# A change to a kernel

A Trainium2 kernel in Tile for eight cores. Each change is traced through the code before it is run; then its result is given, and at the end why.

## The inputs

From the reference program:

~~~python
kernel_name = 'mk_adaln_d1_jaxref_r8_4649f5'
~~~

The reference program's inputs, by name, type and shape, before any split over the cores:

~~~text
L0_attn_x: bfloat16 [4, 512, 256]
L0_attn_attn_norm_w: bfloat16 [256]
L0_attn_ffn_norm_w: bfloat16 [256]
L0_attn_w_qkv: bfloat16 [768, 256]
L0_attn_w_o: bfloat16 [256, 256]
L0_attn_w_up: bfloat16 [1024, 256]
L0_attn_w_down: bfloat16 [256, 512]
L0_ffn_Wg: bfloat16 [704, 256]
L0_ffn_Wu: bfloat16 [704, 256]
L0_ffn_Wd: bfloat16 [256, 704]
L0_ffn_Wr: bfloat16 [8, 256]
L0_ffn_Ag: bfloat16 [8, 16, 256]
L0_ffn_Bg: bfloat16 [8, 704, 16]
L0_ffn_Au: bfloat16 [8, 16, 256]
L0_ffn_Bu: bfloat16 [8, 704, 16]
L0_ffn_Ad: bfloat16 [8, 16, 704]
L0_ffn_Bd: bfloat16 [8, 256, 16]
L0_c: bfloat16 [4, 256]
L0_wmod: bfloat16 [256, 1536]
~~~

## The kernel

This version passes the check below. Parts that the changes do not touch are left out, as marked.

~~~python
import ml_dtypes
import numpy as np
from concourse import mybir
from concourse.libnrt import PhysicalAddress, get_dma_mask_from_physical, logical_to_physical_core_id
BF = mybir.dt.bfloat16
F32 = mybir.dt.float32
F16 = mybir.dt.float16
ALU = mybir.AluOpType
ACT = mybir.ActivationFunctionType
AX = mybir.AxisListType
NEG = -1.0e30
EPS = 1e-5
def input_shard_spec():
    all8 = ("core_a", "core_b", "hbm")
    return {
        "L0_attn_w_o": (all8, None),
        "L0_attn_w_up": (all8, None),
        "L0_attn_w_down": (all8, None),
        "L0_ffn_Wg": (all8, None),
        "L0_ffn_Wu": (all8, None),
        "L0_ffn_Wd": (all8, None),
        "L0_ffn_Ag": (all8, None, None),
# ... lines 23 to 30 left out
def _consts():
# ... lines 32 to 44 left out
    sin = np.sin(ang) * np.where(half == 1, 1.0, -1.0)[:, None]
    pm = ((p[:, None] // 8) % 4 == np.arange(4)[None, :]).astype(np.float64)
    iota = np.tile(np.repeat(np.arange(8.0), 16), (128, 1))
    bfc = np.concatenate([ident, perm, tri, i32, pm, ones] + lm + [iota], 1).astype(ml_dtypes.bfloat16)
    return bfc, np.concatenate([cos, sin], 1).astype(np.float32)
def kernel(tc, ins, outs):
    nc = tc.nc
    V, S, G, T = nc.vector, nc.scalar, nc.gpsimd, nc.tensor
# ... lines 53 to 62 left out
    ):
        def wt(name, shape, dt=BF):
            return W.tile(shape, dt, name=name)
        def at(name, shape, dt=BF):
            return A.tile(shape, dt, name=name)
        held = []
        def pbank(i, dt=F32):
            return P.tile([128, 512 if dt == F32 else 1024], dt, name="p%d" % i, bufs=1)
        def bank(dt=F32):
            return pbank(held.pop(0), dt)
        D = nc.sync.dma_start
# ... lines 74 to 90 left out
        def shard(name, key, n, d, src=None):
            t = wt(name, [n, d])
            D(out=t[:], in_=ins[key][:, :] if src is None else src)
            return t
# ... lines 95 to 120 left out
        idh = wt("idh", [128, 128], F16)
        nwf = wt("nwf", [128, 2], F32)
        TS = [slice(0, 128), slice(128, 256)]
        h = at("h", [128, 2, 256], F32)
# ... lines 125 to 128 left out
        xh = at("xh", [128, 2, 256], F16)
        sq = at("sq", [128, 2, 256])
        rq = at("rq", [128, 2], F32)
        dq = at("dq", [128, 2, 128], F16)
        qks = at("qks", [128, 4, 256], F32)
        modrow = at("modrow", [128, 512], F32)
        W_WO, W_UP, W_DN, W_G, W_U, W_WD, W_AG, W_AU, W_AD, W_BG, W_BU, W_BD, W_N = 0, 64, 320, 448, 624, 800, 992, 1024, 1056, 1152, 1240, 1328, 1360
        FO = [0, 128, 256, 384, 512, 576]
# ... lines 137 to 139 left out
        def allw(o, n, p=slice(0, 128), r=slice(0, 8)):
            return allA[p, r, o:o + n] if o < W_WD else allB[p, r, o - W_WD:o - W_WD + n]
        def tr(pt, o, src):
            T.transpose(pt[0:src.shape[1], o:o + src.shape[0]], src, ident[0:src.shape[0], 0:src.shape[0]])
# ... lines 144 to 150 left out
        bz5 = at("bz5", [128, 2, 128])
        pm = wt("pm", [128, 4], F32)
        hm = wt("hm", [128, 4, 128], F16)
        i32x = wt("i32x", [128, 32, 16])
        zero = wt("zero", [128, 512])
        mhalf = wt("mhalf", [128, 1], F32)
# ... lines 157 to 161 left out
        GR = [slice(32 * g, 32 * g + 32) for g in range(4)]
        nm = at("nm", [128, 2, 2, 4, 4])
        dg = at("dg", [128, 2, 2, 32, 16])
        pTs = [A.tile([128, 32, 128], F16, name="pT%d" % b) for b in range(2)]
        ctxT = at("ctxT", [128, 2, 256], F16)
        x2 = at("x2", [128, 2, 256], F32)
        x2T = at("x2T", [128, 2, 256], F16)
        g2 = at("g2", [128, 512], F32)
        gmg = at("gmg", [128, 512], F32)
        modc = at("modc", [128, 4], F32)
        def wmov(o, n=32):
            return allw(o, n)
        def upw(f, kc):
            return allA[:, f, W_UP + 128 * kc:W_UP + 128 * kc + 128]
        def warm(n, rhs=None, i=6):
            pw = pbank(i)
            for _ in range(n):
                T.matmul(pw[:], lhsT=zero[:, 0:128] if rhs is None else idh[:], rhs=zero[:] if rhs is None else rhs, start=True, stop=True)
        def qk_project(c):
            pa = bank()
            for w, o in ((wqk, 0), (rotT, 256)):
                for kc in (1, 0):
                    T.matmul(pa[:, o:o + 256], lhsT=w[:, c % 2, kc, c // 2], rhs=hT[:, kc], start=kc == 1, stop=kc == 0)
            return pa
        more, F = {}, {}
        def scale(c):
            V.tensor_tensor(qkT[:, c], qks[:, c], more["prq"][:, 0:256], ALU.mult)
        def mask(c, b, E):
            src = qkT[:, c, TS[b]]
            if E is not S:
                E.tensor_tensor(mqk[:, c, b], src.unsqueeze(1).to_broadcast([128, 4, 128]), hm[:], ALU.mult)
            for j in range(4 if E is S else 0):
                S.activation(mqk[:, c, b, j], src, ACT.Copy, scale=pm[:, j:j + 1])
        def pass1(dst, b, c, ch):
            n = 32 * ch + 32
            for ps in GR:
                T.matmul(dst[ps], lhsT=qkT[ps, c, b * 128 + 32 * ch:b * 128 + 32 * ch + 32], rhs=mqk[ps, 2 + c, b, :, 0:n], start=True, stop=False, skip_group_check=True)
            d4 = dst.rearrange("p (j k) -> p j k", j=4)
            for ps in GR:
                T.matmul(d4[ps, :, n - 32:n], lhsT=ident[ps, ps], rhs=tri[ps].unsqueeze(1).to_broadcast([32, 4, 32]), start=False, stop=True, skip_group_check=True)
        smax = {}
        def scores1(b, c, part):
            x = bank()
            if part == 3:
                pass1(x[:], b, c, 3)
                smax[b, c, 3] = x[:]
            elif part == 2:
                pass1(x[:, 0:384], b, c, 2)
                pass1(x[:, 384:512], b, c, 0)
                smax[b, c, 2], smax[b, c, 0] = x[:, 0:384], x[:, 384:512]
            else:
                pass1(x[:, 0:256], b, c, 1)
                smax[b, c, 1] = x[:, 0:256]
        def rmax(b, c, ch):
            V.tensor_reduce(nm[:, b, c, :, ch], smax[b, c, ch].rearrange("p (j k) -> p j k", k=32 * ch + 32), AX.X, ALU.max, negate=True)
        def diag(b, c):
            V.tensor_tensor(dg[:, b, c], nm[:, b, c].rearrange("p j h -> p (j h)").unsqueeze(1).to_broadcast([128, 32, 16]), i32x[:], ALU.mult)
        def scores2(b, c):
            s2 = smax[b, c] = [bank() for _ in range(4)]
            for g, ps in enumerate(GR):
                T.matmul(s2[g][:], lhsT=ones[ps], rhs=dg[ps, b, c].rearrange("p q (j h) -> p j h q", j=4), start=True, stop=False, skip_group_check=True)
            for ch in range(4):
                for g, ps in enumerate(GR):
                    T.matmul(s2[g][:].rearrange("p (j h q) -> p j h q", j=4, h=4)[:, :, ch], lhsT=cbf[ps, 452 + 128 * ch:580 + 128 * ch],
                             rhs=i32[ps].unsqueeze(1).to_broadcast([32, 4, 32]), start=False, stop=False, skip_group_check=True)
            for g, ps in enumerate(GR):
                T.matmul(s2[g][:], lhsT=qkT[ps, 2 + c, TS[b]], rhs=mqk[ps, c, b], start=False, stop=True, skip_group_check=True)
        def exps(b, c, g):
            h0 = c * 16 + g * 4
            S.activation(pTs[b][:, h0:h0 + 4].rearrange("p a k -> p (a k)"), smax[b, c][g][:], ACT.Exp, scale=8 ** -0.5)
        def context_mm(b, c, cx):
            for hh in range(16 * c, 16 * c + 16):
                T.matmul(cx[:, hh * 9:hh * 9 + 9], lhsT=pTs[b][:, hh], rhs=v9[:, b, hh], start=True, stop=True)
        gab = at("gab", [128, 512], F32)
        gsg = at("gsg", [128, 512], F32)
# ... lines 237 to 241 left out
        ow = at("ow", [128, 2, 2, 128], F16)
        nid = at("nid", [128, 128])
        zT = at("zT", [128, 2, 2, 128], F16)
        zm = at("zm", [128, 2, 2, 2, 128])
# ... lines 246 to 254 left out
        def gate(j):
            s = slice(256 * j, 256 * j + 256)
            V.tensor_scalar(gsg[:, s], g2[:, s], 0.0, 0.5, ALU.is_ge, ALU.subtract)
            yield
            V.scalar_tensor_tensor(gab[:, s], gmg[:, s], 0.5, gsg[:, s], ALU.max, ALU.mult)
            yield
        class Block:
            def __init__(self, b):
                self.b, self.ts = b, TS[b]
                self.hna = at("hna%d" % b, [128, 256], F16)
                self.u8, self.v8 = self.small("u8", 8), self.small("v8", 8)
            def small(self, name, n=1, dt=F32):
                return at("%s%d" % (name, self.b), [128, n], dt)
            def cx(self, c, cx=None):
                self.cxt = getattr(self, "cxt", None)
                if self.cxt is None:
                    self.cxt = bank()
                context_mm(self.b, c, self.cxt)
            def cxa(self):
                self.cx(0)
            def cxb(self):
                self.cx(1)
            def rc(self, c=None):
                if c in (None, 0):
                    self.rcp = at("rc%d" % self.b, [128, 32, 1], F32)
                    self.cnt = at("cn%d" % self.b, [128, 256], F16)
                H = slice(0, 32) if c is None else slice(16 * c, 16 * c + 16)
                V.reciprocal(self.rcp[:, H], self.cxt[:, 0:288].rearrange("p (h d) -> p h d", d=9)[:, H, 8:9])
            def cn(self, c=None):
                H = slice(0, 32) if c is None else slice(16 * c, 16 * c + 16)
                V.tensor_tensor(self.cnt[:].rearrange("p (h d) -> p h d", d=8)[:, H], self.cxt[:, 0:288].rearrange("p (h d) -> p h d", d=9)[:, H, 0:8],
                                self.rcp[:, H].to_broadcast([128, H.stop - H.start, 8]), ALU.mult)
            def transposed(self, src, pt):
                for kc in range(2):
                    T.transpose(pt[:, kc * 128:kc * 128 + 128], src[:, kc * 128:kc * 128 + 128], idh[:])
                return pt
            def Tc(self, c=None):
                if c is None:
                    self.ptc = self.transposed(self.cnt, bank(F16))
                else:
                    if c == 0:
                        self.ptc = bank(F16)
                    T.transpose(self.ptc[:, c * 128:c * 128 + 128], self.cnt[:, c * 128:c * 128 + 128], idh[:])
            def ct(self, c=None):
                k = slice(0, 2) if c is None else slice(c, c + 1)
                V.tensor_copy(ctxT[:, k, self.ts], self.ptc[:, 0:256].rearrange("p (k t) -> p k t", k=2)[:, k])
            def wo(self, c=None):
                if c in (None, 0):
                    self.po = bank()
                for kc in range(2) if c is None else (c,):
                    T.matmul(self.po[:, 0:256], lhsT=ctxT[:, kc, self.ts], rhs=wmov(W_WO + 32 * kc), start=kc == 0, stop=kc == 1)
            def rc0(self):
                self.rc(0)
            def rc1(self):
                self.rc(1)
            def cn0(self):
                self.cn(0)
            def cn1(self):
                self.cn(1)
            def Tc0(self):
                self.Tc(0)
            def Tc1(self):
                self.Tc(1)
            def ct0(self):
                self.ct(0)
            def ct1(self):
                self.ct(1)
            def wo0(self):
                self.wo(0)
            def wo1(self):
                self.wo(1)
            def x2(self):
                V.tensor_tensor(x2[:, self.b], h[:, self.b], self.po[:, 0:256], ALU.add)
            def sq(self):
                junk = R.tile([128, 256], BF, name="junk")
                self.msq = self.small("msq")
                V.tensor_tensor_reduce(junk[:], x2[:, self.b], x2[:, self.b], 1.0 / 256, EPS, ALU.mult, ALU.add, self.msq[:])
            def pw(self):
                self.rs = self.small("par")
                G.tensor_tensor(self.rs[:], self.msq[:], mhalf[:], ALU.pow)
            def hn(self):
                V.tensor_scalar(self.hna[:], x2[:, self.b], self.rs[:], None, ALU.mult)
            def T(self):
                self.pt = self.transposed(self.hna, bank(F16))
            def xT0(self):
                V.tensor_scalar(x2T[:, 0, self.ts], self.pt[:, 0:128], nwf[:, 0:1], None, ALU.mult)
            def xT1(self):
                V.tensor_scalar(x2T[:, 1, self.ts], self.pt[:, 128:256], nwf[:, 1:2], None, ALU.mult)
            def xS0(self):
                S.activation(x2T[:, 0, self.ts], self.pt[:, 0:128], ACT.Copy, scale=nwf[:, 0:1])
            def xS1(self):
                S.activation(x2T[:, 1, self.ts], self.pt[:, 128:256], ACT.Copy, scale=nwf[:, 1:2])
            def ha(self):
                S.activation(self.hna[:], x2[:, self.b], ACT.Copy, scale=self.rs[:])
            def Ga(self):
                G.tensor_tensor(xg[:, self.b], x2[:, self.b], ga, ALU.mult)
            def Gb(self):
                G.tensor_tensor(xg[:, self.b], xg[:, self.b], x_sb[:, self.b], ALU.add)
            def U(self, f):
                pg = bank()
                for o, fo in ((0, f), (128, 4 + f)):
                    for kc in range(2):
                        T.matmul(pg[:, o:o + 128], lhsT=upw(fo, kc), rhs=x2T[:, kc, self.ts], start=kc == 0, stop=kc == 1)
                self.up = getattr(self, "up", {})
                self.up[f] = R.tile([128, 128], F32, name="slu", bufs=16), pg
            def u(self, f):
                sg, pg = self.up[f]
                S.activation(sg[:], pg[:, 0:128], ACT.Silu)
            def a(self, f):
                sg, pg = self.up[f]
                V.scalar_tensor_tensor(aT[:, f, self.ts], sg[:], 2.0 ** -6, pg[:, 128:256], ALU.mult, ALU.mult)
            def W(self):
                self.pd = bank()
                for f in range(4):
                    T.matmul(self.pd[:, 0:256], lhsT=aT[:, f, self.ts], rhs=dng[:, f] if self.b else wmov(W_DN + 32 * f), start=f == 0, stop=f == 3)
            def t(self):
                self.t3 = at("t3%d" % self.b, [128, 256], F32)
                V.scalar_tensor_tensor(self.t3[:], self.pd[:, 0:256], 64.0, ga, ALU.mult, ALU.mult)
            def x(self):
                if self.b:
                    V.scalar_tensor_tensor(x3[:, self.b], self.pd[:, 0:256], 64.0, xg[:, self.b], ALU.mult, ALU.add)
                else:
                    V.tensor_tensor(x3[:, self.b], self.t3[:], xg[:, self.b], ALU.add)
            def n(self):
                self.st = self.small("st2", 6)
                V.bn_stats(self.st[:], x3[:, self.b])
            def g(self):
                self.mv = self.small("mv2", 2)
                V.bn_aggr(self.mv[:], self.st[:])
            def p(self):
                ve, self.rs = self.small("pbv"), self.small("pbr")
                V.tensor_scalar(ve[:], self.mv[:, 1:2], EPS, None, ALU.add)
                G.tensor_tensor(self.rs[:], ve[:], mhalf[:], ALU.pow)
            def h(self):
                self.hnt = at("hnb%d" % self.b, [128, 256], F16)
                V.tensor_scalar(self.hnt[:], x3[:, self.b], self.mv[:, 0:1], self.rs[:], ALU.subtract, ALU.mult)
            def E0(self):
                self.Ev(0)
            def E1(self):
                self.Ev(1)
            def F0(self):
                self.Ea(0)
            def F1(self):
                self.Ea(1)
            def Ev(self, kc):
                V.tensor_scalar(h2T[:, kc, self.ts], self.pth[:, kc * 128:kc * 128 + 128], modc[:, 2 + kc:3 + kc], modc[:, kc:kc + 1], ALU.mult, ALU.add)
            def Ea(self, kc):
                S.activation(h2T[:, kc, self.ts], self.pth[:, kc * 128:kc * 128 + 128], ACT.Identity, scale=modc[:, 2 + kc:3 + kc], bias=modc[:, kc:kc + 1])
            def L(self):
                self.pl = bank()
                for kc in range(2):
                    T.matmul(self.pl[:, 0:8], lhsT=h2T[:, kc, self.ts], rhs=arT[:, kc, 256:264], start=kc == 0, stop=kc == 1)
            def Z(self):
                self.pz = pz = bank()
                for i in range(2):
                    for kc in range(2):
                        T.matmul(pz[:, i * 128:i * 128 + 128], lhsT=arT[:, kc, i * 128:i * 128 + 128], rhs=h2T[:, kc, self.ts], start=kc == 0, stop=kc == 1)
            def zc(self):
                S.copy(zT[:, self.b].rearrange("p a b -> p (a b)"), self.pz[:, 0:256])
            def m(self):
                self.m8 = self.small("m8", 8)
                V.max(self.m8[:], self.pl[:, 0:8])
            def i(self):
                self.ix = self.small("ix", 8, mybir.dt.uint32)
                V.max_index(self.ix[:], self.m8[:], self.pl[:, 0:8])
            def f(self):
                self.ixf = self.small("ixf", 8)
                V.tensor_copy(self.ixf[:], self.ix[:])
            def o(self):
                V.tensor_scalar(oh[:, self.b, 0], iota, self.ixf[:, 0:1], None, ALU.is_equal)
            def o1(self):
                V.tensor_scalar(oh[:, self.b, 1], iota, self.ixf[:, 1:2], None, ALU.is_equal)
            def P(self):
                self.pm1 = bank()
                T.matmul(self.pm1[:, 0:128], lhsT=oh[:, self.b, 0], rhs=ident, start=True, stop=True)
                T.matmul(self.pm1[:, 128:256], lhsT=oh[:, self.b, 1], rhs=ident, start=True, stop=False)
                T.matmul(self.pm1[:, 128:256], lhsT=oh[:, self.b, 0], rhs=nid[:], start=False, stop=True)
            def expand(self, E, src, k):
                E.tensor_tensor(zm[:, self.b, :, k], src.unsqueeze(1).to_broadcast([128, 2, 128]), zT[:, self.b], ALU.mult)
            def z0(self):
                self.expand(V, self.pm1[:, 0:128], 0)
            def z1(self):
                self.expand(V, self.pm1[:, 128:256], 1)
            def zs(self):
                self.pmk = at("pmk%d" % self.b, [128, 128])
                S.copy(self.pmk[:], self.pm1[:, 128:256])
            def zp(self):
                self.expand(G, self.pmk[:], 1)
            def ra(self):
                self.d8 = self.small("d8", 8)
                V.tensor_scalar(self.d8[:], self.m8[:], self.m8[:, 0:1], None, ALU.subtract)
            def rt(self):
                self.t8 = self.small("t8", 8)
                S.activation(self.t8[:], self.d8[:], ACT.Tanh, scale=0.5)
            def rb(self):
                V.tensor_scalar(self.u8[:], self.t8[:], -1.0, 1.0, ALU.mult, ALU.add)
            def rv(self):
                V.tensor_scalar(self.v8[:], self.t8[:], 1.0, None, ALU.add)
            def rd(self):
                V.reciprocal(self.u8[:], self.u8[:])
            def re(self):
                self.e8, self.s1 = self.small("e8", 8), self.small("s1", 2)
                V.tensor_tensor_reduce(self.e8[:], self.v8[:], self.u8[:], 1.0, 0.0, ALU.mult, ALU.add, self.s1[:, 0:1])
            def rf(self):
                V.reciprocal(self.s1[:, 1:2], self.s1[:, 0:1])
            def rg(self):
                V.tensor_scalar(self.v8[:, 0:2], self.e8[:, 0:2], self.s1[:, 1:2], None, ALU.mult)
            def rh(self):
                for k in range(2):
                    S.activation(ow[:, self.b, k], idh[:], ACT.Copy, scale=self.v8[:, k:k + 1])
            def R(self):
                self.pm2 = pm2 = bank()
                for k in range(2):
                    T.matmul(pm2[:, k * 128:k * 128 + 128], lhsT=oh[:, self.b, k], rhs=ow[:, self.b, k], start=True, stop=True)
            def rm(self):
                S.copy(mw[:, self.b].rearrange("p a b -> p (a b)"), self.pm2[:, 0:256])
            def H(self):
                self.pth = self.transposed(self.hnt, bank(F16))
        NP = [slice(0, 128)] * 5 + [slice(64, 128)]
        def moe(b):
            st, pend = {}, {}
            def base(f):
# ... lines 477 to 489 left out
                sg = R.tile([128, 128], F32, name="slu", bufs=16)
                ub = R.tile([128, 128], F32, name="upb", bufs=12)
# ... lines 492 to 495 left out
            def slot(f, k):
# ... lines 497 to 506 left out
                sk = R.tile([128, 128], F32, name="slk", bufs=16)
                pend[f, "yw"[k]] = lambda: S.activation(sk[n], gate, ACT.Silu)
                uk = R.tile([128, 128], F32, name="upk", bufs=12)
# ... lines 510 to 513 left out
            def down(f):
                first = not acc
                if first:
                    acc.append(bank())
                T.matmul(acc[0][:, 0:256], lhsT=adT[:, f], rhs=hs[:, b, f], start=first, stop=False, skip_group_check=True)
            accb = []
            def down_base(f):
                first = not accb
                if first:
                    accb.append(bank())
                T.matmul(accb[0][:, 0:256], lhsT=hb[:, b, f], rhs=allw(W_WD + 32 * f, 32), start=first, stop=False, skip_group_check=True)
            def tail_base():
                t = R.tile([128, 256], F32, name="t4")
                x4 = st["x4"] = R.tile([128, 256], F32, name="x4")
                V.tensor_tensor(t[:], accb[0][:, 0:256], gb, ALU.mult)
                yield
                G.tensor_tensor(x4[:], t[:], x3[:, b], ALU.add)
                yield
            def tail():
                pzd, pf = acc[0][:, 0:256], acc[0][:, 256:512]
                zd = R.tile([128, 2, 128], BF, name="zd")
                V.tensor_tensor(zd[:].rearrange("p a b -> p (a b)"), pzd, mw[:, b].rearrange("p a b -> p (a b)"), ALU.mult)
                yield
                for k in range(2):
                    T.matmul(pf, lhsT=zd[:, k], rhs=bdg[:], start=False, stop=k == 1, skip_group_check=True)
                yield
                V.tensor_tensor(mine[b][:], pf, st["x4"][:], ALU.add)
                yield
            return dict(B=base, S=lambda f: slot(f, 0), V=lambda f: slot(f, 1), D=down, d=down_base, tail=tail(), tailb=tail_base(), **{k: lambda f, k=k: pend[f, k]() for k in "cubqsvywghlm"})
        ET = mybir.EngineType
        with tc.manual_schedule(engines={ET.Activation, ET.DVE, ET.Pool, ET.PE}):
# ... lines 545 to 555 left out
            st = [at("stx%d" % b, [128, 6], F32) for b in range(2)]
            ve, rs, vq = (at(n, [128, 2], F32) for n in ("vex", "rsx", "vq"))
            V.tensor_scalar(sc[:], th[:], 1.0, 0.5, ALU.add, ALU.mult)
            V.bn_stats(st[0][:], x_sb[:, 0])
# ... lines 560 to 573 left out
            warm(2, None, 7)
            am, sm, aw, sw = (at(n, [128, 2], F32) for n in ("am", "sm", "aw", "sw"))
            def on(name, f, *a, **k):
                F[name] = lambda: f(*a, **k)
            def stage(f):
                F[f.__name__] = f
                return f
            on("am", S.activation, am[:], cols[:, 2:4], ACT.Copy, bias=1.0)
            on("sm", S.copy, sm[:], cols[:, 0:2])
            on("aw", V.scalar_tensor_tensor, aw[:], cols[:, 2:4], 1.0, nw[:, 0:2], ALU.add, ALU.mult)
            on("sw", V.tensor_tensor, sw[:], cols[:, 0:2], nw[:, 0:2], ALU.mult)
            for b in range(2):
                on("xh%d" % b, V.tensor_scalar, xh[:, b], x_sb[:, b], mv[b][:, 0:1], rs[:, b:b + 1], ALU.subtract, ALU.mult)
            def w_transposes(e):
                pq = more["wt", e] = bank(BF)
                for kc in range(2):
                    for w in range(2):
                        o = kc * 256 + w * 128
                        T.transpose(pq[:, o:o + 128], qkv_n[:, e + 2 * w, kc * 128:kc * 128 + 128], ident)
            def w_rotated(e):
                pr = more["wr", e] = bank()
                for kc in range(2):
                    for w in range(2):
                        o = kc * 256 + w * 128
                        T.matmul(pr[:, o:o + 128], lhsT=qkv_n[:, e + 2 * w, kc * 128:kc * 128 + 128], rhs=perm, start=True, stop=True)
            def w_copy(E, dst, key, e):
                (E.copy if E is S else E.tensor_copy)(dst[:, e].rearrange("p k w n -> p (k w n)"), more[key, e][:, 0:512])
            for e in range(2):
                on("wt%d" % e, w_transposes, e)
                on("wr%d" % e, w_rotated, e)
                for n, E in (("s", S), ("v", V)):
                    on("wc%d%s" % (e, n), w_copy, E, wqk, "wt", e)
                    on("wd%d%s" % (e, n), w_copy, E, rotT, "wr", e)
            px = {}
            def x_transpose(b, kc):
                if kc not in px:
                    px[kc] = bank(F16)
                T.transpose(px[kc][:, b * 128:b * 128 + 128], xh[:, b, kc * 128:kc * 128 + 128], idh[:])
            def squares(kc):
                S.activation(sq[:, kc], px[kc][:, 0:256], ACT.Square, scale=am[:, kc:kc + 1], bias=sm[:, kc:kc + 1])
            def hidden(kc):
                V.tensor_scalar(hT[:, kc], px[kc][:, 0:256], aw[:, kc:kc + 1], sw[:, kc:kc + 1], ALU.mult, ALU.add)
            for kc in range(2):
                for b in range(2):
                    on("px%d%d" % (b, kc), x_transpose, b, kc)
                on("sq%d" % kc, squares, kc)
                on("hT%d" % kc, hidden, kc)
            on("hm", G.tensor_copy, hm[:], cbf[:, 320:324].unsqueeze(2).to_broadcast([128, 4, 128]))
            on("i32x", G.tensor_copy, i32x[:], i32.unsqueeze(2).to_broadcast([128, 32, 16]))
            on("pm", G.tensor_copy, pm[:], cbf[:, 320:324])
            for k in range(2):
                on("shb%d" % k, G.tensor_copy, shb[:, k], shi[:, k:k + 1].to_broadcast([128, 128]))
            @stage
            def pAu():
                more["pA"] = bank(BF)
                for kc in range(2):
                    ks = slice(kc * 128, kc * 128 + 128)
                    tr(more["pA"], W_UP + 128 * kc, up_n[:, ks])
                    tr(more["pA"], W_G + 88 * kc, wg_n[:, ks])
                    tr(more["pA"], W_U + 88 * kc, wu_n[:, ks])
            @stage
            def pAw():
                for kc in range(2):
                    tr(more["pA"], W_WO + 32 * kc, wo_n[:, kc * 128:kc * 128 + 128])
                for f in range(4):
                    tr(more["pA"], W_DN + 32 * f, dn_n[:, f * 128:f * 128 + 128])
            F["pAc"] = lambda: S.copy(partA[:], more["pA"][:, 0:W_WD])
            @stage
            def pB():
                pB = more["pB"] = bank(BF)
                for f in range(6):
                    tr(pB, W_WD - 800 + 32 * f, wd_n[:, FO[f]:FO[f] + 128])
                    tr(pB, W_AD - 800 + 16 * f, ad_n[:, FO[f]:FO[f] + 128])
                for kc in range(2):
                    ks = slice(kc * 128, kc * 128 + 128)
                    tr(pB, W_AG - 800 + 16 * kc, ag_n[:, ks])
                    tr(pB, W_AU - 800 + 16 * kc, au_n[:, ks])
                for key, o in (("Bg", W_BG), ("Bu", W_BU), ("Bd", W_BD)):
                    tr(pB, o - 800, lo_n[key][:].rearrange("p e r -> p (e r)"))
            @stage
            def pBc():
                S.copy(partB[:, 0:W_BG - W_WD], more["pB"][:, 0:W_BG - W_WD])
                S.activation(partB[:, W_BG - W_WD:W_N - W_WD], more["pB"][:, W_BG - W_WD:W_N - W_WD], ACT.Copy, scale=2.0)
            @stage
            def ccA():
                more["gather"] = tc.collective(replica_groups=[list(range(8))], shared_outs=[allA[:], allB[:]], sems=2)
                cc = more["cc"] = more["gather"].__enter__()
                cc.remote_dma_broadcast_einops(allA[:], partA[:], remote_sem=cc.sems[0], repeat="R p f -> S p R f")
            @stage
            def ccB():
                cc = more["cc"]
                cc.remote_dma_broadcast_einops(allB[:], partB[:], remote_sem=cc.sems[1], repeat="R p f -> S p R f")
            @stage
            def ccW():
                cc = more["cc"]
                cc.wait_inc(cc.sems[0], 16, acquire=[allA[:]])
                cc.wait_inc(cc.sems[1], 16, acquire=[allB[:]])
                more["gather"].__exit__(None, None, None)
            @stage
            def pms():
                more["pms"] = bank()
                for b in range(2):
                    for kc in range(2):
                        T.matmul(more["pms"][:, b:b + 1], lhsT=sq[:, kc, TS[b]], rhs=mcol[:], start=kc == 0, stop=kc == 1)
            F["vq"] = lambda: V.tensor_scalar(vq[:], more["pms"][:, 0:2], EPS, None, ALU.add)
            on("rq", G.tensor_tensor, rq[:], vq[:], mhalf[:].to_broadcast([128, 2]), ALU.pow)
            for b in range(2):
                on("dq%d" % b, V.tensor_scalar, dq[:, b], idh[:], rq[:, b:b + 1], None, ALU.mult)
            @stage
            def prq():
                more["prq"] = bank()
                T.matmul(more["prq"][:, 0:256], lhsT=oneh[:], rhs=dq[:].rearrange("p b t -> p (b t)"), start=True, stop=True)
            def project(c):
                more["qp", c] = qk_project(c)
            def rope(c):
                t12 = more["t12", c] = R.tile([128, 2, 256], F32, name="t12", bufs=4)
                V.tensor_tensor(t12[:].rearrange("p w (b t) -> p w b t", b=2), more["qp", c][:].rearrange("p (w b t) -> p w b t", w=2, b=2),
                                cf[:].rearrange("p (w t) -> p w t", w=2).unsqueeze(2).to_broadcast([128, 2, 2, 128]), ALU.mult)
            for c in range(4):
                on("qp%d" % c, project, c)
                on("ro%d" % c, rope, c)
                F["ra%d" % c] = lambda c=c: G.tensor_tensor(qks[:, c], more["t12", c][:, 0], more["t12", c][:, 1], ALU.add)
                on("sc%d" % c, scale, c)
                for b in range(2):
                    on("mk%d%d" % (c, b), mask, c, b, S if c < 2 and (b == 0) else G)
                    on("mv%d%d" % (c, b), mask, c, b, V)
            @stage
            def pvt():
                more["pvt"] = bank(BF)
                for kc in range(2):
                    for c in range(2):
                        T.transpose(more["pvt"][:, kc * 256 + c * 128:kc * 256 + c * 128 + 128], qkv_n[:, 4 + c, kc * 128:kc * 128 + 128], ident)
            F["wvc"] = lambda: S.copy(wv[:].rearrange("p k n -> p (k n)"), more["pvt"][:, 0:512])
            @stage
            def pv():
                more["pv"] = bank()
                for b in range(2):
                    for kc in range(2):
                        T.matmul(more["pv"][:, 256 * b:256 * b + 256], lhsT=hT[:, kc, TS[b]], rhs=wv[:, kc], start=kc == 0, stop=kc == 1)
            for b in range(2):
                F["v9%d" % b] = lambda b=b: S.activation(v9[:, b, :, 0:8], more["pv"][:, 256 * b:256 * b + 256].rearrange("p (h d) -> p h d", d=8), ACT.Copy, scale=rq[:, b:b + 1])
            @stage
            def pmod():
                more["pmod"] = bank()
                for o in (256, 0):
                    for i in range(2):
                        T.matmul(more["pmod"][:, o:o + 256], lhsT=shb[:, i], rhs=wmod[:, i, o:o + 256], start=i == 0, stop=i == 1)
            F["mo1"] = lambda: S.activation(modrow[:, 256:512], more["pmod"][:, 256:512], ACT.Copy, bias=1.0)
            F["mo0"] = lambda: S.copy(modrow[:, 0:256], more["pmod"][:, 0:256])
            for b in range(2):
                on("hm%d" % b, G.tensor_tensor, h[:, b], xh[:, b], modrow[:, 256:512], ALU.mult)
                on("ha%d" % b, G.tensor_tensor, h[:, b], h[:, b], modrow[:, 0:256], ALU.add)
                for c in range(2):
                    for n in (3, 2, 1):
                        on("s1%d%d%d" % (b, c, n), scores1, b, c, n)
                    for n in range(4):
                        on("rx%d%d%d" % (b, c, n), rmax, b, c, n)
                        on("ex%d%d%d" % (b, c, n), exps, b, c, n)
                    on("di%d%d" % (b, c), diag, b, c)
                    on("s2%d%d" % (b, c), scores2, b, c)
            on("jk", S.activation, jk2[:], pTs[1][0:1, 31, 127:128], ACT.Silu)
            on("scx", G.tensor_tensor, sc[:], sc[:], shi[:], ALU.subtract)
            for k in range(2):
                on("shb%d" % (2 + k), G.tensor_copy, shb[:, 2 + k], sc[:, k:k + 1].to_broadcast([128, 128]))
            on("nwf", G.tensor_copy, nwf[:], nw[:, 2:4])
            on("nid", G.tensor_scalar, nid[:], ident, -1.0, None, ALU.mult)
            for n, o in (("g", W_AG), ("u", W_AU)):
                for kc in range(2):
                    p = 0 if n == "g" else 128
                    on("ar%s%d" % (n, kc), G.tensor_copy, arT[:, kc, p:p + 128].rearrange("p (r f) -> p r f", r=8), allw(o + 16 * kc, 16))
            on("adt", G.tensor_copy, adT[:].rearrange("p f (r e) -> p r f e", r=8), allw(W_AD, 96).rearrange("p r (f e) -> p r f e", f=6))
            @stage
            def dma():
                for kc in range(2):
                    D(out=gT[:, kc].rearrange("p (r f) -> p r f", r=8), in_=allw(W_G + 88 * kc, 88))
                    D(out=uT[:, kc].rearrange("p (r f) -> p r f", r=8), in_=allw(W_U + 88 * kc, 88))
                for dst, o in ((bgT, W_BG), (buT, W_BU)):
                    D(out=dst[:].rearrange("p (r f) -> p r f", r=8), in_=allw(o, 88))
                for i, (o, ob) in enumerate(((W_G, W_BG), (W_U, W_BU))):
                    D(out=gu5[:, :, 64 * i:64 * i + 64], in_=allA[:, 7, o:o + 176].rearrange("p (k f) -> p k f", k=2)[:, :, 24:88])
                    D(out=bz5[:, i, 64 * i:64 * i + 64], in_=allB[:, 7, ob - W_WD + 24:ob - W_WD + 88])
            blocks = [Block(0), Block(1)]
            def pg():
                more["pg"] = pg = bank()
                for j, o in enumerate((512, 1280)):
                    for i in range(4):
                        T.matmul(pg[:, 256 * j:256 * j + 256], lhsT=shb[:, i], rhs=wmod[:, i % 2, o:o + 256], start=i == 0, stop=i == 3)
            def pga():
                S.copy(g2[:], more["pg"][:])
            def pgb():
                S.activation(gmg[:], more["pg"][:], ACT.Abs, scale=2.0)
            def mc():
                more["mc"] = mc = bank()
                for j, n in enumerate((3, 4)):
                    for kc in range(2):
                        for i in range(2):
                            T.matmul(mc[:, 2 * j + kc:2 * j + kc + 1], lhsT=wmod[:, i, n * 256 + kc * 128:n * 256 + kc * 128 + 128],
                                     rhs=shi[:, i:i + 1], start=i == 0, stop=i == 1)
                for kc in range(2):
                    T.matmul(mc[:, 8 + 8 * kc:16 + 8 * kc], lhsT=wr_n[:, kc * 128:kc * 128 + 128], rhs=ident[:, 0:8], start=True, stop=True)
            def mca():
                mc = more["mc"]
                S.copy(modc[:, 0:2], mc[:, 0:2])
                S.activation(modc[:, 2:4], mc[:, 2:4], ACT.Copy, bias=1.0)
                S.copy(arT[:, :, 256:264], mc[:, 8:24].rearrange("p (k e) -> p k e", k=2))
            def dn(f):
                G.tensor_tensor(dng[:, f].rearrange("p (r n) -> p r n", r=8), wmov(W_DN + 32 * f), ga.rearrange("p (r n) -> p r n", r=8), ALU.mult)
            def bd():
                G.tensor_tensor(bdg[:].rearrange("p (r n) -> p r n", r=8), wmov(W_BD), gb.rearrange("p (r n) -> p r n", r=8), ALU.mult)
            singles = dict(F, bd=bd, dn0=lambda: dn(0), dn1=lambda: dn(1), dn2=lambda: dn(2), dn3=lambda: dn(3), pg=pg, pga=pga, pgb=pgb, mc=mc, mca=mca)
            script = """
                am sm xh0 aw sw xh1 wt0@0 wr0@1 px00@5 px01@6 px10 px11 wt1@2 wr1@3 wc0s wd0v sq0 hT1 sq1 hT0 wc1s wd1s hm i32x pm shb0 shb1 pAu@7 qp0@5 pms@4 vq rq
                qp2@6 ro0 ra0 ro2 ra2 dq0 dq1 pvt@0 wvc qp3@3 pAw pAc prq@4 pv@1 v90 v91 ro3 ra3 qp1@5 pB@2 pBc ccA sc0 sc2 mv20 sc3 mk30 mv30 s1003@0 s1002@1 s1001@2
                pmod@7 mk00 mv00 mo1 mo0 ro1 ra1 ccB mk21 mv21 mk31 mv31 mk01 mv01 rx003 rx002 sc1 mk10 mv10 rx000 rx001 di00 s1013@7 s1012@6 s1011@5 s200@3,0,1,2
                rx013 rx012 rx010 rx011 di01 ex000 ex001 ex002 ex003 s1103@3 s201@4,7,6,5 s1102@0 s1101@1 rx103 rx102 rx100 rx101 di10 ex010 ex011 ex012 ex013 mk11
                mv11 hm0 ha0 hm1 ha1 ccW s1113@4 s1112@7 s1111@6 s210@2,3,0,1 rx113 rx112 rx110 rx111 di11 ex100 ex101 ex102 ex103 cxa.0@5 cxb.0 s211@2,4,7,6 ex110
                ex111 ex112 ex113 jk scx shb2 shb3 nwf arg0 arg1 aru0 aru1 dma nid adt rc.0 cn.0 Tc.0@3 ct.0 wo.0@0 cxa.1@1 x2.0 sq.0 pw.0 rc0.1 cn0.1 Tc0.1@3 ct0.1
                cxb.1 rc1.1 pg@2 pga pgb cn1.1 hn.0 ha.0 k0 Tc1.1 T.0@7 ct1.1 xT0.0 xT1.0 xS0.0 xS1.0 wo0.1@5 wo1.1 U0.0@4 U1.0@3 u0.0 x2.1 k0 U2.0@0 u1.0 a0.0 sq.1
                pw.1 U3.0@1 u2.0 Ga.0 Gb.0 a1.0 u3.0 a2.0 a3.0 W.0@6 k1 mc@7 mca t.0 x.0 hn.1 ha.1 n.0 T.1@5 g.0 p.0 xT0.1 xT1.1 xS0.1 xS1.1 k1 dn0 dn1 dn2 dn3 bd
                Ga.1 Gb.1 h.0 U0.1@2 u0.1 U1.1@4 u1.1 H.0@5 a0.1 U2.1@3 u2.1 E0.0 E1.0 F0.0 F1.0 U3.1@0 u3.1 L.0@5 Z.0@6 zc.0 a1.1 m.0 a2.1 i.0 a3.1 f.0 B50@1 c50 u50
                W.1@7 o.0 B00@2 c00 u00 x.1 o1.0 P.0@5 B10@4 c10 u10 z0.0 z1.0 zs.0 zp.0 b50 q50 b00 q00 B20@3 c20 u20 n.1 b10 q10 g.1 B30@0 c30 u30 b20 q20 p.1 S50
                y50 S00 y00 ra.0 s50 g50 l50 rt.0 S10 y10 s00 g00 l00 V50 w50 h.1 b30 q30 S20 y20 s10 g10 l10 V00 w00 H.1@7 v50 h50 m50 rb.0 rv.0 D50@6 B40@1 c40 u40
                S30 y30 v00 h00 m00 s20 g20 l20 V10 w10 E0.1 E1.1 F0.1 F1.1 b40 q40 L.1@7 Z.1@5 zc.1 D00 v10 h10 m10 s30 g30 l30 V20 w20 S40 y40 rd.0 re.0 m.1 D10 i.1
                v20 h20 m20 s40 g40 l40 V30 w30 f.1 B51@2 c51 u51 o.1 o1.1 V40 w40 P.1@7 D20 b51 q51 v30 h30 m30 B01@4 c01 u01 z0.1 z1.1 zs.1 zp.1 v40 h40 m40 D30 b01
                q01 rf.0 rg.0 ra.1 B11@3 c11 u11 rt.1 S51 y51 D40 d50@5 d00 d10 d20 d30 d40 j0 j0 b11 q11 rb.1 rv.1 rh.0 s51 g51 l51 S01 y01 B21@0 c21 u21 R.0@1 rm.0
                i0 b21 q21 rd.1 re.1 V51 w51 s01 g01 l01 S11 y11 B31@7 c31 u31 i0 b31 q31 v51 h51 m51 V01 w01 s11 g11 l11 S21 y21 D51@5 i0 rf.1 rg.1 v01 h01 m01 B41@1
                c41 u41 b41 q41 V11 w11 s21 g21 l21 S31 y31 D01 rh.1 v11 h11 m11 V21 w21 s31 g31 l31 S41 y41 D11 R.1@2 rm.1 v21 h21 m21 V31 w31 s41 g41 l41 D21 v31
                h31 m31 V41 w41 d51@6 d01 d11 d21 d31 d41 j1 j1 D31 v41 h41 m41 D41 i1 i1 i1"""
            ms = [moe(0), moe(1)]
            gates = [gate(0), gate(1)]
            warmers = [(1, pTs[0][:, 12:16].rearrange("p a k -> p (a k)")), (3, pTs[1][:, 28:32].rearrange("p a k -> p (a k)")),
                       (5, aT[:, 3, TS[0]].unsqueeze(1).to_broadcast([128, 4, 128])),
                       (2, x2T[:, 1, TS[0]].unsqueeze(1).to_broadcast([128, 4, 128]))]
            for w in script.split():
                w, _, i = w.partition("@")
                held[:] = [int(n) for n in i.split(",")] if i else []
                if w in singles:
                    singles[w]()
                elif "." in w:
                    name, b = w.split(".")
                    if name[-1].isdigit() and name[0] in "Uua":
                        getattr(blocks[int(b)], name[0])(int(name[1]))
                    else:
                        getattr(blocks[int(b)], name)()
                elif w[0] == "k":
                    next(gates[int(w[1])])
                elif w[0] == "W":
                    n, rhs = warmers[int(w[1])]
                    warm(n, rhs, held.pop(0))
                elif w[0] == "j":
                    next(ms[int(w[1])]["tailb"])
                elif w[0] == "i":
                    next(ms[int(w[1])]["tail"])
                else:
                    ms[int(w[2])][w[0]](int(w[1]))
        dst = out[:, :, :].rearrange("b (h k p) d -> p (b h) k d", h=2, k=2)
        def chip(arm):
            first = arm.logical - arm.logical % 8
            return [logical_to_physical_core_id(first + r, arm.node_id_4, trn_type="TRN2") for r in range(8)]
        with tc.collective(replica_groups=[list(range(8))], shared_outs=[land[:]], sems=2) as cc:
            for b in range(2):
                for arm in tc.SwitchCoreId([mybir.EngineType.Pool, mybir.EngineType.SP]):
                    rank, phys = arm.logical % 8, chip(arm)
                    if rank:
                        pa = PhysicalAddress.from_phys(phys[0], node_id=arm.node_id_4)
                        cc.remote_dma(land[:, b, rank - 1, :], mine[b][:], remote_sem=cc.sems[b], pid=pa.pnc, routing_id=pa.rid,
                                      dma_engine_mask=get_dma_mask_from_physical(phys[rank], phys[0]))
                    else:
                        if b == 0:
                            cc.wait_entry_barrier(synchronizes=[land[:, 0]])
                        nc.sync.dma_start(out=dst[:, 0, b, :], in_=mine[b][:])
                        n = sum(bin(get_dma_mask_from_physical(phys[r], phys[0])).count("1") for r in range(1, 8))
                        cc.wait_inc(cc.sems[b], n, acquire=[land[:, b]])
                        nc.sync.dma_start(out=dst[:, 1:8, b, :], in_=land[:, b])
~~~

## The check

Each version is built for the chip and then run in the instruction-level simulator with its race detector on. The run must end, and the outputs must be finite and agree with the reference within bounds. A version can fail by a data race, a semaphore race, a deadlock, NaN or inf, wrong values, a read of memory that it has not written, or a refusal by the build. The simulator fills memory that was never written with NaN and refuses most reads of bytes that still belong to an earlier tile. Tile gives a tile its slot at its first write; tiles of one tag take their slots in the order in which the code first writes them, while other ready work may be reordered; a deadlock over slots is found when the kernel is built.

## Change 1, to the kernel above

~~~diff
--- before.py
+++ after.py
@@ -782,26 +782,24 @@
                 G.tensor_tensor(bdg[:].rearrange("p (r n) -> p r n", r=8), wmov(W_BD), gb.rearrange("p (r n) -> p r n", r=8), ALU.mult)
             singles = dict(F, bd=bd, dn0=lambda: dn(0), dn1=lambda: dn(1), dn2=lambda: dn(2), dn3=lambda: dn(3), pg=pg, pga=pga, pgb=pgb, mc=mc, mca=mca)
             script = """
-                am sm xh0 aw sw xh1 wt0@0 wr0@1 px00@5 px01@6 px10 px11 wt1@2 wr1@3 wc0s wd0v sq0 hT1 sq1 hT0 wc1s wd1s hm i32x pm shb0 shb1 pAu@7 qp0@5 pms@4 vq rq
-                qp2@6 ro0 ra0 ro2 ra2 dq0 dq1 pvt@0 wvc qp3@3 pAw pAc prq@4 pv@1 v90 v91 ro3 ra3 qp1@5 pB@2 pBc ccA sc0 sc2 mv20 sc3 mk30 mv30 s1003@0 s1002@1 s1001@2
-                pmod@7 mk00 mv00 mo1 mo0 ro1 ra1 ccB mk21 mv21 mk31 mv31 mk01 mv01 rx003 rx002 sc1 mk10 mv10 rx000 rx001 di00 s1013@7 s1012@6 s1011@5 s200@3,0,1,2
-                rx013 rx012 rx010 rx011 di01 ex000 ex001 ex002 ex003 s1103@3 s201@4,7,6,5 s1102@0 s1101@1 rx103 rx102 rx100 rx101 di10 ex010 ex011 ex012 ex013 mk11
-                mv11 hm0 ha0 hm1 ha1 ccW s1113@4 s1112@7 s1111@6 s210@2,3,0,1 rx113 rx112 rx110 rx111 di11 ex100 ex101 ex102 ex103 cxa.0@5 cxb.0 s211@2,4,7,6 ex110
-                ex111 ex112 ex113 jk scx shb2 shb3 nwf arg0 arg1 aru0 aru1 dma nid adt rc.0 cn.0 Tc.0@3 ct.0 wo.0@0 cxa.1@1 x2.0 sq.0 pw.0 rc0.1 cn0.1 Tc0.1@3 ct0.1
-                cxb.1 rc1.1 pg@2 pga pgb cn1.1 hn.0 ha.0 k0 Tc1.1 T.0@7 ct1.1 xT0.0 xT1.0 xS0.0 xS1.0 wo0.1@5 wo1.1 U0.0@4 U1.0@3 u0.0 x2.1 k0 U2.0@0 u1.0 a0.0 sq.1
-                pw.1 U3.0@1 u2.0 Ga.0 Gb.0 a1.0 u3.0 a2.0 a3.0 W.0@6 k1 mc@7 mca t.0 x.0 hn.1 ha.1 n.0 T.1@5 g.0 p.0 xT0.1 xT1.1 xS0.1 xS1.1 k1 dn0 dn1 dn2 dn3 bd
-                Ga.1 Gb.1 h.0 U0.1@2 u0.1 U1.1@4 u1.1 H.0@5 a0.1 U2.1@3 u2.1 E0.0 E1.0 F0.0 F1.0 U3.1@0 u3.1 L.0@5 Z.0@6 zc.0 a1.1 m.0 a2.1 i.0 a3.1 f.0 B50@1 c50 u50
-                W.1@7 o.0 B00@2 c00 u00 x.1 o1.0 P.0@5 B10@4 c10 u10 z0.0 z1.0 zs.0 zp.0 b50 q50 b00 q00 B20@3 c20 u20 n.1 b10 q10 g.1 B30@0 c30 u30 b20 q20 p.1 S50
-                y50 S00 y00 ra.0 s50 g50 l50 rt.0 S10 y10 s00 g00 l00 V50 w50 h.1 b30 q30 S20 y20 s10 g10 l10 V00 w00 H.1@7 v50 h50 m50 rb.0 rv.0 D50@6 B40@1 c40 u40
-                S30 y30 v00 h00 m00 s20 g20 l20 V10 w10 E0.1 E1.1 F0.1 F1.1 b40 q40 L.1@7 Z.1@5 zc.1 D00 v10 h10 m10 s30 g30 l30 V20 w20 S40 y40 rd.0 re.0 m.1 D10 i.1
-                v20 h20 m20 s40 g40 l40 V30 w30 f.1 B51@2 c51 u51 o.1 o1.1 V40 w40 P.1@7 D20 b51 q51 v30 h30 m30 B01@4 c01 u01 z0.1 z1.1 zs.1 zp.1 v40 h40 m40 D30 b01
-                q01 rf.0 rg.0 ra.1 B11@3 c11 u11 rt.1 S51 y51 D40 d50@5 d00 d10 d20 d30 d40 j0 j0 b11 q11 rb.1 rv.1 rh.0 s51 g51 l51 S01 y01 B21@0 c21 u21 R.0@1 rm.0
-                i0 b21 q21 rd.1 re.1 V51 w51 s01 g01 l01 S11 y11 B31@7 c31 u31 i0 b31 q31 v51 h51 m51 V01 w01 s11 g11 l11 S21 y21 D51@5 i0 rf.1 rg.1 v01 h01 m01 B41@1
-                c41 u41 b41 q41 V11 w11 s21 g21 l21 S31 y31 D01 rh.1 v11 h11 m11 V21 w21 s31 g31 l31 S41 y41 D11 R.1@2 rm.1 v21 h21 m21 V31 w31 s41 g41 l41 D21 v31
-                h31 m31 V41 w41 d51@6 d01 d11 d21 d31 d41 j1 j1 D31 v41 h41 m41 D41 i1 i1 i1"""
+                sm wt0@7 wr0@0 xh0 shb1 wt1@1 am aw px01@2 sw wc0s shb0 xh1 i32x px10@4 px00 sq0 px11 wd0v pmod@3 W0@7 wr1@7 scx hT1 sq1 hT0 pAu@0 qp2@5 nid wd1s
+                pms@2 vq hm pvt@4 ro2 wc1s qp0@6 pAw qp3@1 rq ra2 wvc pv@4 ro0 dq1 ra0 mo0 dq0 ro3 shb3 pm prq@6 mo1 pAc v90 sc2 qp1@3 ra3 W0@1 sc0 mv20 ro1 pB@1 ccA
+                sc3 s1002@0 s1003@5 rx000 ra1 pBc ccB rx003 mk30 mk21 mk31 mk01 W0@3 s1001@3 rx002 mk00 hm1 sc1 s1013@6 s1011@0 s1012@5 v91 rx001 di00 s200@3,4,1,2
+                mk11 mk10 shb2 hm0 ex003 ccW s1101@7 rx013 rx012 ex002 s1102@6 rx010 rx011 rx101 ex000 di01 rx100 rx102 ex001 s1103@0 rx103 di10 s201@7,2,1,5 ex010
+                s1111@6 rx111 nwf ha1 s1112@3 rx112 s1113@0 rx110 ex011 s210@7,4,6,2 ex013 ex012 cxa.0@5 rx113 ex101 ex102 cxb.0 di11 s211@4,0,1,6 rc.0 cn.0 ex100
+                Tc.0@5 ct.0 ha0 ex103 cxa.1@7 wo.0@5 x2.0 ex113 rc0.1 ex110 pg@6 ex111 ex112 sq.0 cxb.1 dma aru0 pga cn0.1 pw.0 Tc0.1@1 rc1.1 pgb arg0 hn.0 cn1.1 mc@0
+                ct0.1 k0 T.0@5 xT0.0 aru1 Tc1.1 ct1.1 xT1.0 arg1 k0 wo0.1@7 jk wo1.1 U0.0@1 U1.0@5 mca x2.1 sq.1 adt u0.0 a0.0 U2.0@6 Ga.0 pw.1 u1.0 a1.0 U3.0@7 Gb.0
+                dn3 u2.0 a2.0 dn1 u3.0 W0@0 ha.1 a3.0 W.0@1 W0@7 k1 T.1@7 xS0.1 t.0 x.0 n.0 g.0 xS1.1 U1.1@1 dn2 U0.1@7 U2.1@6 p.0 u0.1 a0.1 U3.1@5 u1.1 a1.1 h.0
+                H.0@1 u3.1 u2.1 a2.1 a3.1 dn0 E0.0 E1.0 k1 W.1@7 W0@5 L.0@5 m.0 B00@1 B50@6 c00 u50 c50 Z.0@0 B30@4 B20@2 Ga.1 zc.0 i.0 Gb.1 b50 ra.0 f.0 x.1 o1.0 o.0
+                n.1 u00 rt.0 c20 B10@7 b00 rb.0 u20 g.1 c10 rd.0 P.0@0 B40@5 W0@3 u30 p.1 d50@3 u10 b10 c30 z0.0 rv.0 d00 b20 c40 S10 z1.0 b30 u40 y10 S00 h.1 re.0
+                S50 y00 s10 b40 y50 g50 S20 S30 d10 H.1@0 bd s00 y30 rf.0 E0.1 E1.1 s30 S40 y20 V10 g20 V50 V00 w10 V20 w50 w00 v10 d20 w20 L.1@0 m.1 d30 v50 y40 i.1
+                ra.1 rg.0 l50 f.1 V30 g40 w30 v30 h00 m00 Z.1@7 zc.1 d40 V40 w40 B31@0 rt.1 rh.0 D50@1 B51@4 o1.1 c51 B01@7 l20 o.1 c31 v40 rb.1 B11@6 P.1@5 v20 c11
+                j0 rd.1 z0.1 B41@2 u51 b51 c01 z1.1 l40 u31 B21@3 c21 u21 b31 b21 D00 S51 y51 D10 j0 c41 S31 q11 q01 y31 D20 S11 rv.1 s51 y11 S01 q41 S21 y01 y21 re.1
+                g01 d51@5 s31 s11 V51 w51 S41 d01 rf.1 V31 y41 s21 V01 w31 v51 d11 rg.1 l01 v31 V11 w01 V21 d21 g41 v01 w11 v11 R.0@4 V41 w21 rm.0 D30 v21 D40 i0 l41
+                d31 d41 D51@4 j1 D01 rh.1 w41 D11 i0 R.1@3 v41 rm.1 D21 D31 i0 j1 D41 i1 W0@2 i1 i1"""
             ms = [moe(0), moe(1)]
             gates = [gate(0), gate(1)]
-            warmers = [(1, pTs[0][:, 12:16].rearrange("p a k -> p (a k)")), (3, pTs[1][:, 28:32].rearrange("p a k -> p (a k)")),
+            warmers = [(1, None), (3, pTs[1][:, 28:32].rearrange("p a k -> p (a k)")),
                        (5, aT[:, 3, TS[0]].unsqueeze(1).to_broadcast([128, 4, 128])),
                        (2, x2T[:, 1, TS[0]].unsqueeze(1).to_broadcast([128, 4, 128]))]
             for w in script.split():
~~~

### Trace

1. Hunk inventory.
 - Script string: replaced whole. It fixes engine order under `tc.manual_schedule` and the PSUM bank (`p0`..`p7`, each `bufs=1`) of each stage. No tile, shape or semaphore declaration changes.
 - Doubled tokens now appear once: `mk`/`mv`, `xT`/`xS`, `hn`/`ha`, `E`/`F`, `b`/`q`, `s` or `g`+`l`, `v` or `h`+`m`. `zs`, `zp` and `t.1` have no replacement token.
 - Warm tokens `W0@n` are added at many places; `warmers[0]` becomes `(1, None)`.
 - Parts of `base` and `slot`, and the setup, are left out; their operands cannot be checked.

2. Does the dispatcher accept the tokens? `W0@7` is not in `singles`, has no dot and starts with "W", so it reaches `warm(1, None, 7)`, which multiplies `zero[:, 0:128]` by `zero[:]`. That is the form of the earlier `warm(2, None, 7)`. `W.0@1` has a dot and reaches `Block.W`. `v90` and `v91` are in `singles` as before. The counts fit the generators: `k0` 2, `k1` 2, `j0` 2, `j1` 2, `i0` 3, `i1` 3.

3. Front end: is anything read before it is written? `px01@2` opens `px[1]`; `px10@4` opens `px[0]`. `sq0` follows `px10 px00`; `hT1` follows `px11`, `aw`, `sw`. `pmod@3` follows `shb1` and `shb0`. `scx` precedes `shb3` and `shb2`, and `pg@6` follows both. `qp2@5` needs `wqk[:,0]` and `rotT[:,0]`: `wc0s` and `wd0v` are earlier. `qp3@1` follows `wd1s` and `wc1s`. `hm` precedes `mv20`; `pm` precedes `mk00`, the first ScalarE mask.

4. Banks, front end. With one slot per tag, it is enough here that every reader of the old tile is traced before the next tile's first write.
 - b7: `wt0`, `wc0s`, `W0@7`, `wr1@7`, `wd1s`, then `s1101@7`.
 - b0: `wr0`, `wd0v`, `pAu`, `pAw`, `pAc`, then `s1002@0`, read by `rx000 rx002`, then `s1011@0`.
 - b1: `wt1`, `wc1s`, `qp3`, `ro3`, `W0@1`, `pB`, `pBc`, then `s200`.
 - b6: `qp0`, `ro0`, `prq`; its last reader `sc1` directly precedes `s1013@6`.
 - b4: `px0`, `pvt`, `wvc`, `pv`, `v90`, `v91`, then `s200@3,4,1,2`.
 - b3: `pmod`, `mo0 mo1`, `qp1`, `ro1`, `W0@3`, `s1001`, `rx001`, `s200`.
 - b2: `px1`, `pms`, `vq`, `s200`.
 Every reader is traced before the successor.

5. Masks and scores. The eight masks each occur once: `mv20 mk30 mk21 mk31 mk01 mk00 mk11 mk10`. `s200` needs `mqk[:,0,0]` (`mk00`, earlier) and `dg[0,0]` (`di00` after `rx000 rx003 rx002 rx001`). `s201@7,2,1,5` comes after `rx101`, `ex003`, `ex002`, and `rx012 rx010`. `s210@7,4,6,2` follows `ex010 ex001 rx111 ex011`. `s211@4,0,1,6` follows `ex101 rx113 ex012 ex102`. `di10` and `di11` each follow their four reductions. `cxa.1@7` follows `ex100` and `ex103`, so heads 0 to 15 of `pTs[1]` are complete; `cxb.1` follows `ex112`.

6. Collective. `ccA` follows `pAc`; `ccB` follows `pBc`; `ccW` acquires both outputs and precedes the first `allw` read, `wo.0`. Both sends precede the wait on every core, so no cross-core cycle arises from this order.

7. Middle of the script. `x2.0` needs `ha0`, which precedes it; `x2.1` has `ha1`. `Tc.0@5` follows `rc.0 cn.0` on b5, and `wo.0@5` follows `ct.0`. `pg@6` follows `ex113`; `Tc0.1@1` follows `ex112`; `mc@0` follows `ex111`. `T.0@5` follows `x2.0`. `nwf` precedes `xT0.0`. `hna` is written once per block (`hn.0`, `ha.1`), and `x2T` by `xT` for block 0 and `xS` for block 1; each pair computes the same product. `wo0.1@7` follows `cn1.1`. The eight `U` tiles get banks whose readers are done, for example `U3.0@7` after `x2.1`. `W.1` uses `dng`, filled by `dn3 dn1 dn2 dn0`, all earlier. `x.1` reads `pd` and `xg`, not `t3`, so the missing `t.1` leaves no gap.

8. Do the dropped `zs`/`zp` matter? `zp` wrote `zm[..., 1]`, which `z1` also writes; `z1.0` and `z1.1` remain. `pmk` has only `zp` as reader. No loss.

9. MoE base: could a result be missing? The stage bodies are left out, so roles are read from the token pattern only. In block 0 each f has `c`, `u`, `b`. In block 1, f = 5, 3, 2 have `c u b`, while f = 1, 0, 4 have `c q` and no `u`. That fits `u`+`b` through `upb` and `q` direct from PSUM, two routes to one `hb`. The slots show the same: either `s` or `g`+`l`, either `v` or `h`+`m`, never neither. Every (f, block, k) has `y`/`w`. This is an inference that unseen lines could overturn.

10. Slot order inside a bank. `nid` makes `pm1` second half a difference, so `V` presumably updates what `S` left, and the slot-0 readers must come first. V50 follows `y50 g50`; V20 follows `y20 g20`; V40 follows `y40 g40`; V01 follows `y01 g01`; V41 follows `y41 g41`; V10, V00, V30, V51, V31, V11 and V21 follow their `y` and `s`. Base readers precede each `S`: `q11` before `S11`, `q01` before `S01`, `q41` before `S41`.

11. Late banks.
 - b1: `B00` last read `w00 h00`, then `D50@1`.
 - b4: `B30` until `v30`, `B51@4` until `v51`, `R.0@4`, `rm.0`, `D51@4`.
 - b7: `x.1`, `B10` until `v10`, `Z.1`, `zc.1`, `B01@7`.
 - b6: `B50` until `v50`, `B11`.
 - b5: `L.0` read by `m.0 i.0`, `B40` until `v40`, `P.1`, `z0.1 z1.1`, `d51`.
 - b2: `B20`, `v20`, `B41`, `v41`, `W0@2`.
 - b3: `W0@3`, `d50`, first `j0`, `B21`, `v21`, `R.1`.
 - b0: `Z.0`, `zc.0`, `P.0`, `z0.0 z1.0`, `H.1`, `E0.1 E1.1`, `L.1`, `m.1 i.1`, `B31`.
 No accessor trails its successor.

12. Accumulation groups. `acc` and `accb` use `start=first`; f = 5 is first in all four (`d50`, `D50`, `d51`, `D51`), as before. `i0` comes after `D40`, the last of six; `i1` after `D41`. The tail's `pf` columns start without `start`, relying on bits cleared over the whole bank by the first `D` matmul; the Trainium skill's PSUM page says a `first_mm` clears the 2 KiB bank in the quadrants written. No other group opens there between. `bd` precedes both tails, and `j0`/`j1` pairs precede the third `i`.

13. Rings and routing. `slu` has 16 slots for 20 tiles and `slk` 16 for 24; early tiles have their consumers traced before the 17th write (`s10` long before `y21`). `t12` has exactly four. `rb rd rv re rf rg rh` keep `u8`, `v8` order in both blocks.

14. Weighing. Each dependency points back in trace order, so engine-order waits cannot cycle, and Tile orders same-bank accesses. The riskiest access is the single-route `hb`/`hs` production; the paired pattern `c q` or `c u b` closes it as far as printed. The forecast is that the version passes, with the unseen `base` and `slot` bodies as the remaining doubt.

Verdict before the run: it passes the check (chance of passing: 88 in 100).

### Result

The version passed the check.

## Why change 1 passed

A near version read memory that it had not written, or went out of bounds:

~~~text
concourse.bass_interp.WorkerFailure: Worker process crashed during simulation: 1 (exit code 1), 2 (exit code 1), 3 (exit code 1), 4 (exit code 1), 5 (exit code 1), 6 (exit code 1), 7 (exit code 1), 8 (exit code 1)
Worker 1 raised RuntimeError: Attempt to read data for sbuf tensor pT0_193 (id: 67) accessed memory that's uninitialized
(The other workers' errors are in this exception's `raised`, and on stderr.)
~~~

From that version to this one:

~~~diff
--- before.py
+++ after.py
@@ -800,5 +800,5 @@
             ms = [moe(0), moe(1)]
             gates = [gate(0), gate(1)]
-            warmers = [(1, pTs[0][:, 12:16].rearrange("p a k -> p (a k)")), (3, pTs[1][:, 28:32].rearrange("p a k -> p (a k)")),
+            warmers = [(1, None), (3, pTs[1][:, 28:32].rearrange("p a k -> p (a k)")),
                        (5, aT[:, 3, TS[0]].unsqueeze(1).to_broadcast([128, 4, 128])),
                        (2, x2T[:, 1, TS[0]].unsqueeze(1).to_broadcast([128, 4, 128]))]
~~~

The place that could most easily have broken is the operand of the new `W0@n` tokens. The passing kernel's script had no `W0` token, so its `warmers[0]` entry over `pTs[0][:, 12:16]` was never used. The new script calls it eight times, and three of those calls (`W0@7`, `W0@1`, `W0@3`) stand before `ex003`. In the code, heads 12 to 15 of `pTs[0]` are written only by `exps(0, 0, 3)`, which is `ex003`, since `h0 = c * 16 + g * 4`.

The near version kept the `pTs[0]` entry, and its run stopped with a read of `pT0_193` that was uninitialized. `name="pT%d" % b` ties that name to `pTs[0]`. The reader is likely the matmul of the first `W0@7`; the message does not name it.

With `(1, None)`, `warm` takes `zero[:, 0:128]` and `zero[:]` and reads no `pTs` byte. `zero`'s write is in left-out lines, but the printed `warm(2, None, 7)` already reads it before the script. The warm product is read by nobody. The deciding rule, that memory must be written before it is read, comes from the check and the message.

The trace in hindsight. The forecast was right. Step 2 decided it: it followed `W0@7` to `warm(1, None, 7)`, with `zero` for both operands. It did not say that the former operand, `pTs[0][:, 12:16]`, would be unwritten at three of the eight `W0` calls, and step 14 named a different access as riskiest.

Step 1 is false in "`zs`, `zp` and `t.1` have no replacement token": the earlier script has `t.0` but no `t.1`, so of these three only the `zs` and `zp` tokens were dropped. Step 7's "missing `t.1`" repeats it; its reading of `x.1` is right.

Steps 9 and 10 rested on the left-out bodies of `base` and `slot`. The pass settles for the simulator that the single-route tokens produce what is read; the chip run is not run.

To carry over. When a reordered schedule starts using a dummy-work entry that was unused before, find who writes its operand and check that the write stands before the first use.
